# A change to a kernel

A Trainium2 kernel in raw Bass. Each change is traced through the code before it is run; then its result is given, and at the end why.

## The inputs

From the reference program:

~~~python
kernel_name = 'mk_adj_resnorm_d1_adj_r2_5933f7'
_drawn_inputs = setup_inputs
def setup_inputs(seed: int=0):
    np.random.seed(seed)
    _w = jnp.asarray
    def _rec_inputs():
        import jax
        import jax.numpy as jnp
        _gk = jax.random.key(seed)
        x = -0.0001538 + 1 * jax.random.normal(jax.random.fold_in(_gk, 1), (8, 1024, 384), jnp.float32)
        _a = jax.random.bernoulli(jax.random.fold_in(_gk, 2), 0.0078125, (8, 1024, 1024))
        _a = jnp.logical_or(_a, jnp.eye(1024, dtype=bool))
        adj = _a
        return (x, adj)
    x, adj = _rec_inputs()
    def _L0_gnn_setup():
        import jax, jax.numpy as jnp
        import numpy as np
        B, S, H = (4, 1024, 384)
        NUM_HEADS = 6
        HEAD_SIZE = H // NUM_HEADS
        NEG = -9000000000000000.0
        def _heads(x):
            b, s, _ = x.shape
            return x.reshape(b, s, NUM_HEADS, HEAD_SIZE).transpose(0, 2, 1, 3)
        key = jax.random.key(seed)
        ks = jax.random.split(key, 10)
        seq_inputs = jax.random.normal(ks[0], (B, S, H), dtype=jnp.float32)
        gm = jax.random.randint(ks[1], (B, S, S), 0, 2) > 0
        graph_mask = gm | jnp.eye(S, dtype=bool)[None]
        sc = 1.0 / np.sqrt(H)
        Wq = jax.random.normal(ks[2], (H, H), dtype=jnp.float32) * sc
        bq = jnp.zeros((H,), dtype=jnp.float32)
        Wk = jax.random.normal(ks[3], (H, H), dtype=jnp.float32) * sc
        bk = jnp.zeros((H,), dtype=jnp.float32)
        Wv = jax.random.normal(ks[4], (H, H), dtype=jnp.float32) * sc
        bv = jnp.zeros((H,), dtype=jnp.float32)
        Wf = jax.random.normal(ks[5], (H, H), dtype=jnp.float32) * sc
        bf = jnp.zeros((H,), dtype=jnp.float32)
        return {'seq_inputs': seq_inputs, 'Wq': Wq, 'bq': bq, 'Wk': Wk, 'bk': bk, 'Wv': Wv, 'bv': bv, 'Wf': Wf, 'bf': bf, 'graph_mask': graph_mask}
    _L0_gnn_all = _L0_gnn_setup()
    _L0_gnn_in = {k: v for k, v in _L0_gnn_all.items() if k in ('Wq', 'bq', 'Wk', 'bk', 'Wv', 'bv', 'Wf', 'bf')}
    del _L0_gnn_all
    return {'x': x, 'adj': adj, 'L0_gnn_Wq': _L0_gnn_in['Wq'], 'L0_gnn_bq': _L0_gnn_in['bq'], 'L0_gnn_Wk': _L0_gnn_in['Wk'], 'L0_gnn_bk': _L0_gnn_in['bk'], 'L0_gnn_Wv': _L0_gnn_in['Wv'], 'L0_gnn_bv': _L0_gnn_in['bv'], 'L0_gnn_Wf': _L0_gnn_in['Wf'], 'L0_gnn_bf': _L0_gnn_in['bf']}
def setup_inputs(seed=0):
    import zlib
    import numpy as np
    out = dict(_drawn_inputs(seed))
    spreads = {'L0_gnn_bq': (0.0, 0.1),
     'L0_gnn_bk': (0.0, 0.1),
     'L0_gnn_bv': (0.0, 0.1),
     'L0_gnn_bf': (0.0, 0.1)}
    factors = {}
    for name, (base, spread) in spreads.items():
        noise = np.random.default_rng([zlib.crc32(name.encode()), seed]).standard_normal(out[name].shape)
        drawn = base * np.exp(spread * noise) if base else spread * noise
        out[name] = jnp.asarray(drawn.astype(out[name].dtype))
    for name, factor in factors.items():
        out[name] = (out[name] * factor).astype(out[name].dtype)
    return out
~~~

## The kernel

This version passes the check below. Parts that the changes do not touch are left out, as marked.

~~~python
from contextlib import ExitStack
import concourse.bass as bass
from concourse import mybir
F32 = mybir.dt.float32
F32R = mybir.dt.float32r
U8 = mybir.dt.uint8
ALU = mybir.AluOpType
ACT = mybir.ActivationFunctionType
P = 128
NEG = 9.0e15
EPS = 1e-5
HUGE = 3.0e38
HEADS = 6
def first_jobs():
    stacks = [("k", 0, s) for s in range(4)] + [("q", 0, 0)]
    stacks += [("k", 1, s) for s in range(4)] + [("q", 1, 0)]
    stacks += [("k", 2, s) for s in range(4)] + [("q", 2, 0)]
    jobs = stacks[:7]
    for tile, stack in enumerate(stacks[7:]):
        jobs += [("v", tile, 0), stack]
    return jobs
def batch_steps(units, with_next):
    steps = []
    for t in range(units):
        steps.append(("scores", t))
        if t >= 2:
            steps.append(("turn", t - 2))
        steps.append(("exp", t))
        if t >= 6:
            steps.append(("mix", (t - 6) // 4, (t - 6) % 4))
        if t % 4 == 1 and t >= 5:
            steps.append(("denominators", (t - 5) // 4))
        if t % 4 == 2 and t >= 6:
            steps.append(("spread", (t - 6) // 4))
        if t % 4 == 1 and t >= 9:
            steps.append(("context", (t - 9) // 4))
        if t % 4 == 2 and 6 <= t <= 38:
            n = (t - 6) // 4
            steps.append(("job", ("q", n % 3, 1 + n // 3)))
        if t >= 20 and (t - 20) % 12 < 2:
            steps.append(("project", (t - 20) // 12, (t - 20) % 12))
        if t >= 22 and (t - 22) % 12 == 0:
            steps.append(("deviation", (t - 22) // 12))
        if t >= 23 and (t - 23) % 12 == 0:
            steps.append(("normalise", (t - 23) // 12))
        if 8 <= t < 12:
            steps.append(("residual", t - 8))
        if t == 12 and with_next:
            steps.append(("load x",))
        if t % 12 >= 10 and (t < 40 or with_next):
            steps.append(("mask", t // 12 + 1, t % 12 - 10))
        if with_next and 39 <= t < 47:
            steps.append(("job", ("x", t - 39, 0)))
    pairs = units // 4
    jobs = [("job", j) for j in first_jobs()] if with_next else []
    steps += [("turn", units - 2), ("mix", pairs - 2, 2)] + jobs[:2]
    steps += [("turn", units - 1), ("mix", pairs - 2, 3), ("context", pairs - 2)] + jobs[2:4]
    steps += [("denominators", pairs - 1), ("mix", pairs - 1, 0)] + jobs[4:5]
    steps += [("spread", pairs - 1), ("mix", pairs - 1, 1)] + jobs[5:6]
    steps += [("mix", pairs - 1, 2)] + jobs[6:7]
    steps += [("mix", pairs - 1, 3), ("context", pairs - 1)] + jobs[7:11]
    steps += [("project", 3, 0), ("project", 3, 1)] + jobs[11:13]
    steps += [("deviation", 3)] + jobs[13:14] + [("normalise", 3)] + jobs[14:]
    return steps
def graph_attention(nc, x, adj, wq, bq, wk, bk, wv, bv, wf, bf, out):
    BATCH, S, H = x.shape
    FT = H // P
    TT = S // P
    HS = H // HEADS
    GQ = 2 * P
    UNITS = HEADS * TT
    PAIRS = UNITS // 4
    assert (S, H, HS, FT) == (1024, 384, 64, 3)
    SCALE = -1.0 / 8.0
    first = first_jobs()
    start_jobs = [("x", n, 0) for n in range(TT)] + first
    loop_jobs = [("q", n % 3, 1 + n // 3) for n in range(9)] + start_jobs
    start_stacks = [j for j in start_jobs if j[0] in "kq"]
    loop_stacks = [j for j in loop_jobs if j[0] in "kq"]
    start_splits = [j for j in start_jobs if j[0] != "v"]
    loop_splits = [j for j in loop_jobs if j[0] != "v"]
    COPIES = {"k": 4, "q": 8}
# ... lines 83 to 85 left out
    spread_dram = nc.dram_tensor("spread_dram", [2, 4, P], F32, kind="Internal").ap()
    with ExitStack() as ctx:
        def sb(name, shape, dt):
            return ctx.enter_context(nc.sbuf_tensor(name, shape, dt))
        def sem(name):
            return ctx.enter_context(nc.semaphore(name))
        k_stack = sb("k_stack", [P, HEADS, S], F32R)
        q_home = sb("q_home", [P, HEADS, GQ], F32R)
        q_swap = sb("q_swap", [P, HEADS, GQ], F32R)
        v_all = sb("v_all", [P, TT, H], F32)
# ... lines 96 to 105 left out
        part_hi = sb("part_hi", [P, 2, GQ], F32R)
        part_lo = sb("part_lo", [P, 2, GQ], F32R)
        context = sb("context", [P, GQ], F32)
# ... lines 109 to 113 left out
        bias_qk = sb("bias_qk", [P, 2, FT], F32)
        bv_rows = sb("bv_rows", [P, H], F32)
# ... lines 116 to 122 left out
        deviation = sb("deviation", [P, 2], F32)
        inv_dev = sb("inv_dev", [P, 2], F32)
        score_ps = ctx.enter_context(nc.psum_tensor("score_ps", [P, 2, S], F32))
        turn_ps = ctx.enter_context(nc.psum_tensor("turn_ps", [P, 2, 4, P], F32))
        context_ps = ctx.enter_context(nc.psum_tensor("context_ps", [P, 512], F32))
        misc_ps = ctx.enter_context(nc.psum_tensor("misc_ps", [P, 512], F32))
        weight_raw = prob_t[:].rearrange("p a b c d -> p (a b c d)")[:, 0:4 * FT * H].rearrange(
            "p (w t h) -> p w t h", w=4, t=FT)
        weights_in = sem("weights_in")
        biases_in = sem("biases_in")
        bias_scaled = sem("bias_scaled")
        weights_hi_done = sem("weights_hi_done")
        weights_done = sem("weights_done")
# ... lines 136 to 141 left out
        masked = sem("masked")
# ... lines 143 to 153 left out
        hi_done = sem("hi_done")
        job_out = sem("job_out")
        stacked = [sem(f"stacked{i}") for i in range(2)]
# ... lines 157 to 168 left out
        def jobs_through(b, job, per=(start_jobs, loop_jobs)):
            before, loop = per
            if b is None:
                return before.index(job) + 1
            return b * len(loop) + (len(before) + loop.index(job) + 1)
        def copies_through(b, job, slot):
            def total(jobs, offset):
                return sum(16 * COPIES[j[0]] for n, j in enumerate(jobs) if (n + offset) % 2 == slot)
            if b is None:
                return total(start_stacks[:start_stacks.index(job) + 1], 0)
            n = len(start_stacks)
            return b * total(loop_stacks, n) + (
                total(start_stacks, 0) + total(loop_stacks[:loop_stacks.index(job) + 1], n))
        def stack_slot(b, job):
            n = start_stacks.index(job) if b is None else len(start_stacks) + loop_stacks.index(job)
            return n % 2
        def wait_part_slot(eng, b, job):
            jobs = start_stacks if b is None else loop_stacks
            n, slot = jobs.index(job), stack_slot(b, job)
            if n >= 2:
                eng.wait_ge(stacked[slot], copies_through(b, jobs[n - 2], slot))
            elif b is not None:
                eng.wait_ge(stacked[slot], first_copies(b, start_stacks[-1], slot))
        def first_jobs_through(b, job):
            return b * len(loop_jobs) + (start_jobs.index(job) + 1)
        def first_copies(b, job, slot):
            def total(jobs):
                return sum(16 * COPIES[j[0]] for n, j in jobs)
            in_slot = [(n, j) for n, j in enumerate(start_stacks) if n % 2 == slot]
            begun = total((n, j) for n, j in in_slot if n <= start_stacks.index(job))
            each = total(in_slot) + total((n, j) for n, j in enumerate(loop_stacks[:9])
                                          if (n + len(start_stacks)) % 2 == slot)
            return b * each + begun
        def job_bank(job, width=GQ):
            if job in first:
                k = first.index(job)
                return score_ps[:, (k % 4) // 2, (k % 2) * 512:(k % 2) * 512 + width]
            return misc_ps[:, 0:width]
        block = ctx.enter_context(nc.Block())
        @block.sync
        def _(sp):
            for w, src in enumerate((wq, wk, wv, wf)):
                sp.dma_start(weight_raw[:, w], src.rearrange("(t p) n -> p t n", p=P)).then_inc(weights_in, 16)
            sp.dma_start(x_in[:], x_tiles[0]).then_inc(x_loaded, 16)
            for n, src in enumerate((bq, bk)):
                sp.dma_start(bias_raw[:, n, :], src.rearrange("(t p) -> p t", p=P),
                             allow_slow_non_contiguous=True).then_inc(biases_in, 16)
            sp.dma_start(bv_rows[:], bv.partition_broadcast(P)).then_inc(biases_in, 16)
            sp.dma_start(bf_rows[:], bf.partition_broadcast(P)).then_inc(biases_in, 16)
            for qt in range(2):
                sp.dma_start(adj_in[:, qt, :], adj_rows[qt * P:(qt + 1) * P, :]).then_inc(adj_loaded[qt], 16)
            for g in range(4):
                sp.sem_inc(stored[g], 16)
            def stack(b, job):
                sp.wait_ge(job_out, jobs_through(b, job))
                kind, pair, piece = job
                slot = stack_slot(b, job)
                a, c = 2 * pair, 2 * pair + 1
                if kind == "k":
                    cols = slice(piece * GQ, (piece + 1) * GQ)
                    lay = [(k_stack, cols, part_hi, part_lo)]
                else:
                    cols = slice(0, GQ)
                    lay = [(q_home, cols, part_hi, part_lo), (q_swap, cols, part_lo, part_hi)]
                for dst, at, own, other in lay:
                    for to, head, src, rows in ((0, a, own, 0), (64, a, other, 0),
                                                (64, c, own, 64), (0, c, other, 64)):
                        sp.dma_start(dst[to:to + 64, head, at].bitcast(F32),
                                     src[rows:rows + 64, slot, :].bitcast(F32)).then_inc(stacked[slot], 16)
            def body(b, with_next):
                for step in batch_steps(UNITS, with_next):
                    kind = step[0]
                    if kind == "job" and step[1][0] in "kq":
                        stack(b, step[1])
                    elif kind == "denominators":
                        pair = step[1]
                        sp.wait_ge(inv_done, b * PAIRS + (pair + 1))
                        sp.wait_ge(context_done, b * PAIRS + (pair + 1))
                        sp.dma_start(spread_dram[pair % 2].rearrange("c p -> p c"), inv_sum[:, pair % 2, :],
                                     allow_slow_non_contiguous=True).then_inc(spread_out[pair % 2], 16)
                    elif kind == "spread":
                        pair = step[1]
                        sp.wait_ge(spread_out[pair % 2], b * (8 * PAIRS) + 16 * (pair // 2 + 1))
                        for head in range(2):
                            src = spread_dram[pair % 2, 2 * head:2 * head + 2, :].rearrange("c p -> (c p)")
                            sp.dma_start(inv_rows[64 * head:64 * head + 64, pair % 2, :],
                                         src.partition_broadcast(64)).then_inc(spread_in[pair % 2], 16)
                    elif kind == "mask":
                        group, qt = step[1:]
                        if not with_next and group == 3:
                            continue
                        sp.wait_ge(mask_done, b * 8 + (2 * group + qt + 1))
                        sp.dma_start(adj_in[:, qt, :],
                                     adj_rows[bass.ds(b * S + ((group + 1) * GQ + qt * P), P), :]
                                     ).then_inc(adj_loaded[qt], 16)
                    elif kind == "load x":
                        sp.wait_ge(res_done, b * TT + TT)
                        sp.dma_start(x_in[:], x_tiles[b + 1]).then_inc(x_loaded, 16)
                    elif kind == "normalise":
                        group = step[1]
                        sp.wait_ge(normalised, b * TT + 2 * (group + 1))
                        sp.dma_start(out_tiles[b, :, 2 * group:2 * group + 2, :],
                                     res[:, 2 * group:2 * group + 2, :]).then_inc(stored[group], 16)
            sp.wait_ge(mask_done, 2)
            for qt in range(2):
                sp.dma_start(adj_in[:, qt, :],
                             adj_rows[GQ + qt * P:GQ + (qt + 1) * P, :]).then_inc(adj_loaded[qt], 16)
            for job in start_stacks:
                stack(None, job)
# ... lines 278 to 280 left out
            for g in range(4):
                sp.wait_ge(stored[g], 16 * (BATCH + 1))
        @block.tensor
        def _(pe):
# ... lines 285 to 287 left out
            def three_products(dst, pieces):
                for t, (left_hi, left_lo, right_hi, right_lo) in enumerate(pieces):
                    pe.matmul(dst, left_hi, right_hi, start=(t == 0), stop=False)
                    pe.matmul(dst, left_hi, right_lo, start=False, stop=False)
                    last = pe.matmul(dst, left_lo, right_hi, start=False, stop=(t == FT - 1))
                return last
            def wait_misc(b, last_job, sums):
                if last_job is not None:
                    pe.wait_ge(job_out, last_job)
                if b is not None:
                    pe.wait_ge(sum_done, b * TT + (sums + 1))
            def transpose_x(b, tile, last_job, sums):
                if tile == 0:
                    pe.wait_ge(x_loaded, 16 if b is None else b * 16 + 32)
                wait_misc(b, last_job, sums)
                for t in range(FT):
                    last = pe.transpose(misc_ps[:, t * P:(t + 1) * P], x_in[:, tile, t * P:(t + 1) * P], ident[:])
                last.then_inc(job_done, 1)
            def wait_score_bank(b, job):
                k = first.index(job)
                if k == 0:
                    pe.wait_ge(job_out, jobs_through(b, ("x", TT - 1, 0)))
                if k >= 4:
                    pe.wait_ge(job_out, jobs_through(b, first[k - 4]))
                elif b is not None:
                    pe.wait_ge(masked, b * UNITS + (UNITS + 1 + k // 2))
                return score_ps[:, (k % 4) // 2, (k % 2) * 512:(k % 2) * 512 + 512]
            def project_qk(dst, kind, pair, piece):
                w = 1 if kind == "k" else 0
                feat = slice(pair * P, (pair + 1) * P)
                tok = slice(piece * GQ, (piece + 1) * GQ)
                three_products(dst[:, 0:GQ], [
                    (weight_hi[:, w, t, feat], weight_lo[:, w, t, feat], xt_hi[:, t, tok], xt_lo[:, t, tok])
                    for t in range(FT)]).then_inc(job_done, 1)
            def project_v(dst, tile):
                tok = slice(tile * P, (tile + 1) * P)
                three_products(dst[:, 0:H], [
                    (xt_hi[:, t, tok], xt_lo[:, t, tok], weight_hi[:, 2, t, :], weight_lo[:, 2, t, :])
                    for t in range(FT)]).then_inc(job_done, 1)
            def first_job(b, job):
                dst = wait_score_bank(b, job)
                if job[0] == "v":
                    project_v(dst, job[1])
                else:
                    project_qk(dst, *job)
            def body(b, with_next):
                sums = 0
                misc_job = first_jobs_through(b, start_jobs[-1])
                for step in batch_steps(UNITS, with_next):
                    kind = step[0]
                    if kind == "scores":
                        t = step[1]
                        group, pair, head, qt = t // 12, t % 12 // 4, t % 2, t % 4 // 2
                        h = 2 * pair + head
                        pe.wait_ge(masked, b * UNITS + (t + 1))
                        if t < 2:
                            pe.wait_ge(job_out, first_jobs_through(b, first[21 + t]))
                        if t % 4 == 0 and group == 0:
                            for slot in range(2):
                                pe.wait_ge(stacked[slot], first_copies(b, ("q", pair, 0), slot))
                        elif t % 4 == 0:
                            slot = stack_slot(b, ("q", pair, group))
                            pe.wait_ge(stacked[slot], copies_through(b, ("q", pair, group), slot))
# ... lines 351 to 357 left out
                    elif kind == "turn":
                        u = step[1]
                        pe.wait_ge(exp_done, b * UNITS + (u + 1))
                        for half in range(2):
                            pe.wait_ge(copied[half], b * UNITS + (u + 1))
                            for i in range(4):
                                kt = 4 * half + i
                                last = pe.transpose(turn_ps[:, half, i, :], prob[:, u % 3, kt * P:(kt + 1) * P],
                                                    ident[:])
                            last.then_inc(turned[half], 1)
                    elif kind == "mix":
                        pair, chunk = step[1:]
                        if chunk == 0:
                            if pair == 0:
                                pe.wait_ge(job_out, first_jobs_through(b, ("v", TT - 1, 0)))
                            for half in range(2):
                                pe.wait_ge(copied[half], b * UNITS + (4 * pair + 5))
                            pe.wait_ge(context_done, b * PAIRS + (pair + 2))
                        for kt in (2 * chunk, 2 * chunk + 1):
                            for head in range(2):
# ... lines 378 to 381 left out
                        if chunk == 3:
                            last.then_inc(mixed, 1)
                    elif kind == "job":
                        job = step[1]
# ... lines 386 to 388 left out
                        elif job in first:
                            first_job(b, job)
                        else:
                            wait_misc(b, misc_job, sums)
                            project_qk(misc_ps, *job)
                            misc_job = jobs_through(b, job)
                    elif kind == "project":
# ... lines 396 to 403 left out
                        sums += 1
            pe.wait_ge(ident_done, 1)
            for tile in range(TT):
                transpose_x(None, tile, tile or None, 0)
            pe.wait_ge(weights_done, 4)
            for job in first:
                first_job(None, job)
# ... lines 411 to 414 left out
        def _(act):
            act.sem_inc(copied[0], 1)
            def high_part(b, job):
                kind, n, piece = job
                act.wait_ge(job_done, jobs_through(b, job))
                if kind == "x":
                    src = misc_ps[:, 0:H].rearrange("p (t q) -> p t q", t=FT)
                    nc.scalar.activation(xt_hi[:, :, n * P:(n + 1) * P], src, ACT.Copy).then_inc(hi_done, 1)
                    return
                wait_part_slot(act, b, job)
                w = 1 if kind == "k" else 0
                nc.scalar.activation(part_hi[:, stack_slot(b, job), :], job_bank(job), ACT.Identity,
                                     bias=bias_qk[:, w, n:n + 1]).then_inc(hi_done, 1)
            def body(b, with_next):
                for step in batch_steps(UNITS, with_next):
                    kind = step[0]
                    if kind == "turn":
                        u = step[1]
                        pair, head, qt = u // 4, u % 2, u % 4 // 2
                        if u % 4 == 0:
                            act.wait_ge(mixed, b * PAIRS + (pair + 1))
                        act.wait_ge(turned[0], b * UNITS + (u + 1))
                        nc.scalar.activation(prob_t[:, pair % 2, head, 0:4, qt * P:(qt + 1) * P],
                                             turn_ps[:, 0], ACT.Copy).then_inc(copied[0], 1)
                    elif kind == "exp":
                        t = step[1]
                        col = 2 * (t % 2) + t % 4 // 2
                        act.wait_ge(masked, b * UNITS + (t + 3))
                        nc.scalar.activation(prob[:, t % 3, :], prob[:, t % 3, :], ACT.Exp, scale=-1.0,
                                             bias=row_min[:, t % 4:t % 4 + 1],
                                             accum_out=row_sum[:, t // 4 % 2, col:col + 1]).then_inc(exp_done, 1)
                    elif kind == "job" and step[1][0] != "v":
                        high_part(b, step[1])
                    elif kind == "context":
                        pair = step[1]
                        act.wait_ge(context_done, b * PAIRS + (pair + 3))
                        if pair % 3 == 0:
                            act.wait_ge(projected, b * TT + (2 * (pair // 3) + 1))
                        nc.scalar.activation(context_hi[:, pair % 3, :], context[:],
                                             ACT.Copy).then_inc(context_hi_done, 1)
                    elif kind == "deviation":
                        act.wait_ge(var_done, b * 4 + (step[1] + 1))
                        nc.scalar.activation(deviation[:], var_eps[:], ACT.Sqrt).then_inc(deviation_done, 1)
            act.wait_ge(weights_in, 64)
            for w in range(4):
                nc.scalar.activation(weight_hi[:, w], weight_raw[:, w], ACT.Copy,
                                     scale=SCALE if w == 0 else 1.0).then_inc(weights_hi_done, 1)
            act.wait_ge(bias_scaled, 2)
            for job in start_splits:
                high_part(None, job)
            with act.Fori(0, BATCH - 1) as b:
                body(b, True)
            body(BATCH - 1, False)
        @block.vector
        def _(dve):
# ... lines 470 to 473 left out
            def job_result(b, job):
                kind, n, piece = job
                if kind == "v":
                    dve.wait_ge(job_done, jobs_through(b, job))
                    nc.vector.tensor_tensor(v_all[:, n, :], job_bank(job, H), bv_rows[:], ALU.add).then_inc(job_out, 1)
                    return
                dve.wait_ge(hi_done, jobs_through(b, job, (start_splits, loop_splits)))
                if kind == "x":
                    tok = slice(n * P, (n + 1) * P)
                    src = misc_ps[:, 0:H].rearrange("p (t q) -> p t q", t=FT)
                    nc.vector.tensor_tensor(xt_lo[:, :, tok], src, xt_hi[:, :, tok], ALU.subtract).then_inc(job_out, 1)
                    return
                w, slot = (1 if kind == "k" else 0), stack_slot(b, job)
                nc.vector.scalar_tensor_tensor(out=part_lo[:, slot, :], in0=job_bank(job),
                                               scalar=bias_qk[:, w, n:n + 1], in1=part_hi[:, slot, :],
                                               op0=ALU.add, op1=ALU.subtract).then_inc(job_out, 1)
            def body(b, with_next):
                for step in batch_steps(UNITS, with_next):
# ... lines 492 to 540 left out
                    elif kind == "normalise":
# ... lines 542 to 545 left out
                        for tile in range(2):
                            n = 2 * group + tile
                            nc.vector.tensor_scalar(res[:, n, :], res[:, n, :], mean_var[:, tile, 0:1],
                                                    inv_dev[:, tile:tile + 1], ALU.subtract,
                                                    ALU.mult).then_inc(normalised, 1)
            dve.wait_ge(biases_in, 64)
            nc.vector.tensor_scalar(bias_qk[:, 0, :], bias_raw[:, 0, :], SCALE, None, ALU.mult).then_inc(bias_scaled, 1)
            nc.vector.tensor_copy(bias_qk[:, 1, :], bias_raw[:, 1, :]).then_inc(bias_scaled, 1)
            for w in range(4):
                dve.wait_ge(weights_hi_done, w + 1)
                nc.vector.scalar_tensor_tensor(out=weight_lo[:, w], in0=weight_raw[:, w],
                                               scalar=SCALE if w == 0 else 1.0, in1=weight_hi[:, w],
                                               op0=ALU.mult, op1=ALU.subtract).then_inc(weights_done, 1)
            dve.wait_ge(bias_scaled, 2)
            for job in start_jobs:
                job_result(None, job)
# ... lines 562 to 565 left out
        def _(pool):
            pool.sem_inc(context_lo_done, 1)
            def make_mask(qt):
                nc.gpsimd.tensor_scalar(mask[:, qt, :], adj_in[:, qt, :], -NEG, NEG, ALU.mult,
                                        ALU.add).then_inc(mask_done, 1)
            def body(b, with_next):
                for step in batch_steps(UNITS, with_next):
                    kind = step[0]
                    if kind == "mask":
                        group, qt = step[1:]
                        pool.wait_ge(adj_loaded[qt], b * 64 + 16 * (group + 1))
                        pool.wait_ge(masked, b * UNITS + (12 * (group - 1) + 12 + 2 * qt))
                        pool.sem_inc(pool_waited, 1)
                        make_mask(qt)
                    elif kind == "residual":
                        g = step[1]
                        pool.wait_ge(x_loaded, b * 16 + 16)
                        pool.wait_ge(stored[g], b * 16 + 16)
                        for n in (2 * g, 2 * g + 1):
                            nc.gpsimd.tensor_tensor(res[:, n, :], x_in[:, n, :], bf_rows[:],
                                                    ALU.add).then_inc(res_done, 1)
                    elif kind == "context":
                        pair = step[1]
                        pool.wait_ge(context_hi_done, b * PAIRS + (pair + 1))
                        nc.gpsimd.tensor_tensor(context_lo[:, pair % 3, :], context[:], context_hi[:, pair % 3, :],
                                                ALU.subtract).then_inc(context_lo_done, 1)
            nc.gpsimd.memset(ident[:], 0.0).then_inc(ident_clear, 1)
            pool.wait_ge(ident_clear, 1)
            nc.gpsimd.affine_select(out=ident[:], in_=ident[:], compare_op=ALU.not_equal, fill=1.0, base=0,
                                    pattern=[[-1, P]], channel_multiplier=1).then_inc(ident_done, 1)
            for qt in range(2):
                pool.wait_ge(adj_loaded[qt], 16)
                make_mask(qt)
            pool.wait_ge(biases_in, 64)
            with pool.Fori(0, BATCH - 1) as b:
                body(b, True)
            body(BATCH - 1, False)
_INS = ["x", "adj", "L0_gnn_Wq", "L0_gnn_bq", "L0_gnn_Wk", "L0_gnn_bk", "L0_gnn_Wv", "L0_gnn_bv", "L0_gnn_Wf",
        "L0_gnn_bf"]
def kernel(**inputs):
# ... lines 606 to 610 left out
    for name in _INS:
        a = _np.ascontiguousarray(inputs[name])
        arrays[f"in_{name}_dram"] = a
        args.append(nc.dram_tensor(f"in_{name}_dram", a.shape, mybir.dt.from_np(a.dtype), kind="ExternalInput").ap())
    out = nc.dram_tensor("out_0_dram", inputs["x"].shape, F32, kind="ExternalOutput").ap()
# ... lines 616 to 618 left out
~~~

## The check

Each version is built for the chip and then run in the instruction-level simulator with its race detector on. The run must end, and the outputs must be finite and agree with the reference within bounds. A version can fail by a data race, a semaphore race, a deadlock, NaN or inf, wrong values, a read of memory that it has not written, or a refusal by the build. The simulator fills memory that was never written with NaN and refuses most reads of bytes that still belong to an earlier tile. The race detector takes semaphore waits and drains, with what follows from them, as order. Queue order serves between TensorE's matmuls and transposes, except in the row-tile case below; on another engine it does not order a compute instruction's write after an earlier compute instruction's read, whatever the distance. It also counts as data races, when nothing orders them, two engines on one PSUM bank and 32-partition quadrant, reads included; two matmuls from different row tiles of one tiling mode into one bank and quadrant; and two Pool instructions in which different Q7 cores both read or both write the same 16 partitions, the cores being counted from each operand's start partition. A wait on an engine's compute instruction covers its earlier compute instructions. Most reads of SBUF or PSUM bytes last written under another tensor's name are refused, padding included.

## Change 1, to the kernel above

~~~diff
--- before.py
+++ after.py
@@ -12,13 +12,7 @@
 HUGE = 3.0e38
 HEADS = 6
 def first_jobs():
-    stacks = [("k", 0, s) for s in range(4)] + [("q", 0, 0)]
-    stacks += [("k", 1, s) for s in range(4)] + [("q", 1, 0)]
-    stacks += [("k", 2, s) for s in range(4)] + [("q", 2, 0)]
-    jobs = stacks[:7]
-    for tile, stack in enumerate(stacks[7:]):
-        jobs += [("v", tile, 0), stack]
-    return jobs
+    return [job for pair in range(3) for job in (("k", pair, 0), ("k", pair, 1), ("q", pair, 0))]
 def batch_steps(units, with_next):
     steps = []
     for t in range(units):
@@ -26,8 +20,10 @@
         if t >= 2:
             steps.append(("turn", t - 2))
         steps.append(("exp", t))
-        if t >= 6:
-            steps.append(("mix", (t - 6) // 4, (t - 6) % 4))
+        if t < 6:
+            steps += [("job", ("v", tile, 0)) for tile in ((0, 1), (2, 3), (4,), (5,), (6,), (7,))[t]]
+        if t >= 7 and t % 2 == 1:
+            steps.append(("mix", (t - 7) // 4, (t - 7) % 4 // 2))
         if t % 4 == 1 and t >= 5:
             steps.append(("denominators", (t - 5) // 4))
         if t % 4 == 2 and t >= 6:
@@ -37,12 +33,12 @@
         if t % 4 == 2 and 6 <= t <= 38:
             n = (t - 6) // 4
             steps.append(("job", ("q", n % 3, 1 + n // 3)))
-        if t >= 20 and (t - 20) % 12 < 2:
-            steps.append(("project", (t - 20) // 12, (t - 20) % 12))
-        if t >= 22 and (t - 22) % 12 == 0:
-            steps.append(("deviation", (t - 22) // 12))
+        if t >= 20 and (t - 20) % 12 in (0, 2):
+            steps.append(("project", (t - 20) // 12, (t - 20) % 12 // 2))
         if t >= 23 and (t - 23) % 12 == 0:
-            steps.append(("normalise", (t - 23) // 12))
+            steps.append(("deviation", (t - 23) // 12))
+        if t >= 24 and (t - 24) % 12 == 0:
+            steps.append(("normalise", (t - 24) // 12))
         if 8 <= t < 12:
             steps.append(("residual", t - 8))
         if t == 12 and with_next:
@@ -51,16 +47,15 @@
             steps.append(("mask", t // 12 + 1, t % 12 - 10))
         if with_next and 39 <= t < 47:
             steps.append(("job", ("x", t - 39, 0)))
-    pairs = units // 4
     jobs = [("job", j) for j in first_jobs()] if with_next else []
-    steps += [("turn", units - 2), ("mix", pairs - 2, 2)] + jobs[:2]
-    steps += [("turn", units - 1), ("mix", pairs - 2, 3), ("context", pairs - 2)] + jobs[2:4]
-    steps += [("denominators", pairs - 1), ("mix", pairs - 1, 0)] + jobs[4:5]
-    steps += [("spread", pairs - 1), ("mix", pairs - 1, 1)] + jobs[5:6]
-    steps += [("mix", pairs - 1, 2)] + jobs[6:7]
-    steps += [("mix", pairs - 1, 3), ("context", pairs - 1)] + jobs[7:11]
-    steps += [("project", 3, 0), ("project", 3, 1)] + jobs[11:13]
-    steps += [("deviation", 3)] + jobs[13:14] + [("normalise", 3)] + jobs[14:]
+    last = units // 4 - 1
+    steps += [("turn", units - 2)] + jobs[:1] + [("turn", units - 1), ("mix", last - 1, 1)]
+    steps += [("denominators", last), ("context", last - 1)] + jobs[1:2]
+    steps += [("spread", last), ("mix", last, 0)] + jobs[2:4]
+    steps += [("mix", last, 1), ("context", last)] + jobs[4:6]
+    steps += [("normalise", 2)]
+    steps += [("project", 3, 0), ("project", 3, 1)] + jobs[6:]
+    steps += [("deviation", 3), ("normalise", 3)]
     return steps
 def graph_attention(nc, x, adj, wq, bq, wk, bk, wv, bv, wf, bf, out):
     BATCH, S, H = x.shape
@@ -74,12 +69,8 @@
     SCALE = -1.0 / 8.0
     first = first_jobs()
     start_jobs = [("x", n, 0) for n in range(TT)] + first
-    loop_jobs = [("q", n % 3, 1 + n // 3) for n in range(9)] + start_jobs
-    start_stacks = [j for j in start_jobs if j[0] in "kq"]
-    loop_stacks = [j for j in loop_jobs if j[0] in "kq"]
-    start_splits = [j for j in start_jobs if j[0] != "v"]
+    loop_jobs = [("v", n, 0) for n in range(TT)] + [("q", n % 3, 1 + n // 3) for n in range(9)] + start_jobs
     loop_splits = [j for j in loop_jobs if j[0] != "v"]
-    COPIES = {"k": 4, "q": 8}
     x_tiles = x.rearrange("b (t p) h -> b p t h", p=P)
     out_tiles = out.rearrange("b (t p) h -> b p t h", p=P)
     adj_rows = adj.rearrange("b s k -> (b s) k")
@@ -103,8 +94,6 @@
         mask = sb("mask", [P, 2, S], F32)
         prob = sb("prob", [P, 3, S], F32)
         prob_t = sb("prob_t", [P, 2, 2, TT, GQ], F32)
-        part_hi = sb("part_hi", [P, 2, GQ], F32R)
-        part_lo = sb("part_lo", [P, 2, GQ], F32R)
         context = sb("context", [P, GQ], F32)
         context_hi = sb("context_hi", [P, FT, GQ], F32R)
         context_lo = sb("context_lo", [P, FT, GQ], F32R)
@@ -128,7 +117,7 @@
         misc_ps = ctx.enter_context(nc.psum_tensor("misc_ps", [P, 512], F32))
         weight_raw = prob_t[:].rearrange("p a b c d -> p (a b c d)")[:, 0:4 * FT * H].rearrange(
             "p (w t h) -> p w t h", w=4, t=FT)
-        weights_in = sem("weights_in")
+        weights_in = [sem(f"weights_in{w}") for w in range(4)]
         biases_in = sem("biases_in")
         bias_scaled = sem("bias_scaled")
         weights_hi_done = sem("weights_hi_done")
@@ -153,7 +142,7 @@
         job_done = sem("job_done")
         hi_done = sem("hi_done")
         job_out = sem("job_out")
-        stacked = [sem(f"stacked{i}") for i in range(2)]
+        q_swapped = [sem(f"q_swapped{pair}") for pair in range(3)]
         projected = sem("projected")
         res_done = sem("res_done")
         sum_done = sem("sum_done")
@@ -166,50 +155,35 @@
         dve_waited = sem("dve_waited")
         pool_waited = sem("pool_waited")
         stored = [sem(f"stored{g}") for g in range(4)]
-        def jobs_through(b, job, per=(start_jobs, loop_jobs)):
-            before, loop = per
+        def jobs_through(b, job, before=start_jobs, loop=loop_jobs):
             if b is None:
                 return before.index(job) + 1
             return b * len(loop) + (len(before) + loop.index(job) + 1)
-        def copies_through(b, job, slot):
-            def total(jobs, offset):
-                return sum(16 * COPIES[j[0]] for n, j in enumerate(jobs) if (n + offset) % 2 == slot)
-            if b is None:
-                return total(start_stacks[:start_stacks.index(job) + 1], 0)
-            n = len(start_stacks)
-            return b * total(loop_stacks, n) + (
-                total(start_stacks, 0) + total(loop_stacks[:loop_stacks.index(job) + 1], n))
-        def stack_slot(b, job):
-            n = start_stacks.index(job) if b is None else len(start_stacks) + loop_stacks.index(job)
-            return n % 2
-        def wait_part_slot(eng, b, job):
-            jobs = start_stacks if b is None else loop_stacks
-            n, slot = jobs.index(job), stack_slot(b, job)
-            if n >= 2:
-                eng.wait_ge(stacked[slot], copies_through(b, jobs[n - 2], slot))
-            elif b is not None:
-                eng.wait_ge(stacked[slot], first_copies(b, start_stacks[-1], slot))
+        def splits_through(b, job):
+            return jobs_through(b, job, start_jobs, loop_splits)
         def first_jobs_through(b, job):
             return b * len(loop_jobs) + (start_jobs.index(job) + 1)
-        def first_copies(b, job, slot):
-            def total(jobs):
-                return sum(16 * COPIES[j[0]] for n, j in jobs)
-            in_slot = [(n, j) for n, j in enumerate(start_stacks) if n % 2 == slot]
-            begun = total((n, j) for n, j in in_slot if n <= start_stacks.index(job))
-            each = total(in_slot) + total((n, j) for n, j in enumerate(loop_stacks[:9])
-                                          if (n + len(start_stacks)) % 2 == slot)
-            return b * each + begun
-        def job_bank(job, width=GQ):
+        def score_bank(job):
+            return (first.index(job) + 3) % 4
+        def job_bank(job):
             if job in first:
-                k = first.index(job)
-                return score_ps[:, (k % 4) // 2, (k % 2) * 512:(k % 2) * 512 + width]
-            return misc_ps[:, 0:width]
+                bank = score_bank(job)
+                return score_ps[:, bank // 2, (bank % 2) * 512:(bank % 2) * 512 + 512]
+            return misc_ps[:]
+        def job_parts(job):
+            kind, pair, piece = job
+            if kind == "k":
+                width, cols, stack = 512, slice(piece * 512, piece * 512 + 512), k_stack
+            else:
+                width, cols, stack = GQ, slice(0, GQ), q_home
+            upper, lower = slice(0, 64), slice(64, P)
+            return width, stack, cols, ((2 * pair, upper, lower), (2 * pair + 1, lower, upper))
         block = ctx.enter_context(nc.Block())
         @block.sync
         def _(sp):
-            for w, src in enumerate((wq, wk, wv, wf)):
-                sp.dma_start(weight_raw[:, w], src.rearrange("(t p) n -> p t n", p=P)).then_inc(weights_in, 16)
             sp.dma_start(x_in[:], x_tiles[0]).then_inc(x_loaded, 16)
+            for w, src in ((1, wk), (0, wq), (2, wv), (3, wf)):
+                sp.dma_start(weight_raw[:, w], src.rearrange("(t p) n -> p t n", p=P)).then_inc(weights_in[w], 16)
             for n, src in enumerate((bq, bk)):
                 sp.dma_start(bias_raw[:, n, :], src.rearrange("(t p) -> p t", p=P),
                              allow_slow_non_contiguous=True).then_inc(biases_in, 16)
@@ -219,27 +193,18 @@
                 sp.dma_start(adj_in[:, qt, :], adj_rows[qt * P:(qt + 1) * P, :]).then_inc(adj_loaded[qt], 16)
             for g in range(4):
                 sp.sem_inc(stored[g], 16)
-            def stack(b, job):
+            def swap_q(b, job):
+                pair = job[1]
                 sp.wait_ge(job_out, jobs_through(b, job))
-                kind, pair, piece = job
-                slot = stack_slot(b, job)
-                a, c = 2 * pair, 2 * pair + 1
-                if kind == "k":
-                    cols = slice(piece * GQ, (piece + 1) * GQ)
-                    lay = [(k_stack, cols, part_hi, part_lo)]
-                else:
-                    cols = slice(0, GQ)
-                    lay = [(q_home, cols, part_hi, part_lo), (q_swap, cols, part_lo, part_hi)]
-                for dst, at, own, other in lay:
-                    for to, head, src, rows in ((0, a, own, 0), (64, a, other, 0),
-                                                (64, c, own, 64), (0, c, other, 64)):
-                        sp.dma_start(dst[to:to + 64, head, at].bitcast(F32),
-                                     src[rows:rows + 64, slot, :].bitcast(F32)).then_inc(stacked[slot], 16)
+                for to, at in ((0, 64), (64, 0)):
+                    sp.dma_start(q_swap[to:to + 64, 2 * pair:2 * pair + 2, :].bitcast(F32),
+                                 q_home[at:at + 64, 2 * pair:2 * pair + 2, :].bitcast(F32)
+                                 ).then_inc(q_swapped[pair], 16)
             def body(b, with_next):
                 for step in batch_steps(UNITS, with_next):
                     kind = step[0]
-                    if kind == "job" and step[1][0] in "kq":
-                        stack(b, step[1])
+                    if kind == "job" and step[1][0] == "q":
+                        swap_q(b, step[1])
                     elif kind == "denominators":
                         pair = step[1]
                         sp.wait_ge(inv_done, b * PAIRS + (pair + 1))
@@ -273,8 +238,8 @@
             for qt in range(2):
                 sp.dma_start(adj_in[:, qt, :],
                              adj_rows[GQ + qt * P:GQ + (qt + 1) * P, :]).then_inc(adj_loaded[qt], 16)
-            for job in start_stacks:
-                stack(None, job)
+            for pair in range(3):
+                swap_q(None, ("q", pair, 0))
             with sp.Fori(0, BATCH - 1) as b:
                 body(b, True)
             body(BATCH - 1, False)
@@ -310,26 +275,19 @@
                 if k >= 4:
                     pe.wait_ge(job_out, jobs_through(b, first[k - 4]))
                 elif b is not None:
-                    pe.wait_ge(masked, b * UNITS + (UNITS + 1 + k // 2))
-                return score_ps[:, (k % 4) // 2, (k % 2) * 512:(k % 2) * 512 + 512]
-            def project_qk(dst, kind, pair, piece):
-                w = 1 if kind == "k" else 0
+                    pe.wait_ge(masked, b * UNITS + (UNITS + 1 + score_bank(job) // 2))
+            def project_qk(kind, pair, piece):
+                w, width = (1, 512) if kind == "k" else (0, GQ)
                 feat = slice(pair * P, (pair + 1) * P)
-                tok = slice(piece * GQ, (piece + 1) * GQ)
-                three_products(dst[:, 0:GQ], [
+                tok = slice(piece * width, (piece + 1) * width)
+                three_products(job_bank((kind, pair, piece))[:, 0:width], [
                     (weight_hi[:, w, t, feat], weight_lo[:, w, t, feat], xt_hi[:, t, tok], xt_lo[:, t, tok])
                     for t in range(FT)]).then_inc(job_done, 1)
-            def project_v(dst, tile):
+            def project_v(tile):
                 tok = slice(tile * P, (tile + 1) * P)
-                three_products(dst[:, 0:H], [
+                three_products(misc_ps[:, 0:H], [
                     (xt_hi[:, t, tok], xt_lo[:, t, tok], weight_hi[:, 2, t, :], weight_lo[:, 2, t, :])
                     for t in range(FT)]).then_inc(job_done, 1)
-            def first_job(b, job):
-                dst = wait_score_bank(b, job)
-                if job[0] == "v":
-                    project_v(dst, job[1])
-                else:
-                    project_qk(dst, *job)
             def body(b, with_next):
                 sums = 0
                 misc_job = first_jobs_through(b, start_jobs[-1])
@@ -341,13 +299,9 @@
                         h = 2 * pair + head
                         pe.wait_ge(masked, b * UNITS + (t + 1))
                         if t < 2:
-                            pe.wait_ge(job_out, first_jobs_through(b, first[21 + t]))
-                        if t % 4 == 0 and group == 0:
-                            for slot in range(2):
-                                pe.wait_ge(stacked[slot], first_copies(b, ("q", pair, 0), slot))
-                        elif t % 4 == 0:
-                            slot = stack_slot(b, ("q", pair, group))
-                            pe.wait_ge(stacked[slot], copies_through(b, ("q", pair, group), slot))
+                            pe.wait_ge(job_out, first_jobs_through(b, first[6 + 2 * t]))
+                        if t % 4 == 0:
+                            pe.wait_ge(q_swapped[pair], b * 128 + 32 * (group + 1))
                         q = slice(qt * P, (qt + 1) * P)
                         for n, q_stack in enumerate((q_home, q_swap)):
                             for half in range(2):
@@ -369,17 +323,17 @@
                         pair, chunk = step[1:]
                         if chunk == 0:
                             if pair == 0:
-                                pe.wait_ge(job_out, first_jobs_through(b, ("v", TT - 1, 0)))
+                                pe.wait_ge(job_out, jobs_through(b, ("v", TT - 1, 0)))
                             for half in range(2):
                                 pe.wait_ge(copied[half], b * UNITS + (4 * pair + 5))
                             pe.wait_ge(context_done, b * PAIRS + (pair + 2))
-                        for kt in (2 * chunk, 2 * chunk + 1):
+                        for kt in range(4 * chunk, 4 * chunk + 4):
                             for head in range(2):
                                 col = (2 * (pair % 3) + head) * HS
                                 last = pe.matmul(context_ps[64 * head:64 * head + 64, 0:GQ],
                                                  v_all[:, kt, col:col + HS], prob_t[:, pair % 2, head, kt, :],
                                                  start=(kt == 0), stop=(kt == TT - 1))
-                        if chunk == 3:
+                        if chunk == 1:
                             last.then_inc(mixed, 1)
                     elif kind == "job":
                         job = step[1]
@@ -387,10 +341,14 @@
                             transpose_x(b, job[1], misc_job, sums)
                             misc_job = jobs_through(b, job)
                         elif job in first:
-                            first_job(b, job)
+                            wait_score_bank(b, job)
+                            project_qk(*job)
                         else:
                             wait_misc(b, misc_job, sums)
-                            project_qk(misc_ps, *job)
+                            if job[0] == "v":
+                                project_v(job[1])
+                            else:
+                                project_qk(*job)
                             misc_job = jobs_through(b, job)
                     elif kind == "project":
                         group, tile = step[1:]
@@ -405,9 +363,11 @@
             pe.wait_ge(ident_done, 1)
             for tile in range(TT):
                 transpose_x(None, tile, tile or None, 0)
+            for job in first:
+                pe.wait_ge(weights_done, 1 if job[0] == "k" else 2)
+                wait_score_bank(None, job)
+                project_qk(*job)
             pe.wait_ge(weights_done, 4)
-            for job in first:
-                first_job(None, job)
             with pe.Fori(0, BATCH - 1) as b:
                 body(b, True)
             body(BATCH - 1, False)
@@ -421,10 +381,11 @@
                     src = misc_ps[:, 0:H].rearrange("p (t q) -> p t q", t=FT)
                     nc.scalar.activation(xt_hi[:, :, n * P:(n + 1) * P], src, ACT.Copy).then_inc(hi_done, 1)
                     return
-                wait_part_slot(act, b, job)
-                w = 1 if kind == "k" else 0
-                nc.scalar.activation(part_hi[:, stack_slot(b, job), :], job_bank(job), ACT.Identity,
-                                     bias=bias_qk[:, w, n:n + 1]).then_inc(hi_done, 1)
+                width, stack, cols, heads = job_parts(job)
+                for head, rows, _ in heads:
+                    last = nc.scalar.activation(stack[rows, head, cols], job_bank(job)[rows, 0:width], ACT.Identity,
+                                                bias=bias_qk[rows, 1 if kind == "k" else 0, n:n + 1])
+                last.then_inc(hi_done, 1)
             def body(b, with_next):
                 for step in batch_steps(UNITS, with_next):
                     kind = step[0]
@@ -455,12 +416,12 @@
                     elif kind == "deviation":
                         act.wait_ge(var_done, b * 4 + (step[1] + 1))
                         nc.scalar.activation(deviation[:], var_eps[:], ACT.Sqrt).then_inc(deviation_done, 1)
-            act.wait_ge(weights_in, 64)
-            for w in range(4):
+            for w in (1, 0, 2, 3):
+                act.wait_ge(weights_in[w], 16)
                 nc.scalar.activation(weight_hi[:, w], weight_raw[:, w], ACT.Copy,
                                      scale=SCALE if w == 0 else 1.0).then_inc(weights_hi_done, 1)
             act.wait_ge(bias_scaled, 2)
-            for job in start_splits:
+            for job in start_jobs:
                 high_part(None, job)
             with act.Fori(0, BATCH - 1) as b:
                 body(b, True)
@@ -475,18 +436,21 @@
                 kind, n, piece = job
                 if kind == "v":
                     dve.wait_ge(job_done, jobs_through(b, job))
-                    nc.vector.tensor_tensor(v_all[:, n, :], job_bank(job, H), bv_rows[:], ALU.add).then_inc(job_out, 1)
+                    nc.vector.tensor_tensor(v_all[:, n, :], misc_ps[:, 0:H], bv_rows[:], ALU.add).then_inc(job_out, 1)
                     return
-                dve.wait_ge(hi_done, jobs_through(b, job, (start_splits, loop_splits)))
+                dve.wait_ge(hi_done, splits_through(b, job))
                 if kind == "x":
                     tok = slice(n * P, (n + 1) * P)
                     src = misc_ps[:, 0:H].rearrange("p (t q) -> p t q", t=FT)
                     nc.vector.tensor_tensor(xt_lo[:, :, tok], src, xt_hi[:, :, tok], ALU.subtract).then_inc(job_out, 1)
                     return
-                w, slot = (1 if kind == "k" else 0), stack_slot(b, job)
-                nc.vector.scalar_tensor_tensor(out=part_lo[:, slot, :], in0=job_bank(job),
-                                               scalar=bias_qk[:, w, n:n + 1], in1=part_hi[:, slot, :],
-                                               op0=ALU.add, op1=ALU.subtract).then_inc(job_out, 1)
+                width, stack, cols, heads = job_parts(job)
+                for head, rows, other in heads:
+                    last = nc.vector.scalar_tensor_tensor(
+                        out=stack[other, head, cols], in0=job_bank(job)[rows, 0:width],
+                        scalar=bias_qk[rows, 1 if kind == "k" else 0, n:n + 1], in1=stack[rows, head, cols],
+                        op0=ALU.add, op1=ALU.subtract)
+                last.then_inc(job_out, 1)
             def body(b, with_next):
                 for step in batch_steps(UNITS, with_next):
                     kind = step[0]
@@ -551,8 +515,8 @@
             dve.wait_ge(biases_in, 64)
             nc.vector.tensor_scalar(bias_qk[:, 0, :], bias_raw[:, 0, :], SCALE, None, ALU.mult).then_inc(bias_scaled, 1)
             nc.vector.tensor_copy(bias_qk[:, 1, :], bias_raw[:, 1, :]).then_inc(bias_scaled, 1)
-            for w in range(4):
-                dve.wait_ge(weights_hi_done, w + 1)
+            for n, w in enumerate((1, 0, 2, 3)):
+                dve.wait_ge(weights_hi_done, n + 1)
                 nc.vector.scalar_tensor_tensor(out=weight_lo[:, w], in0=weight_raw[:, w],
                                                scalar=SCALE if w == 0 else 1.0, in1=weight_hi[:, w],
                                                op0=ALU.mult, op1=ALU.subtract).then_inc(weights_done, 1)
~~~

### Trace

1. The hunks, in order.
- `first_jobs`: nine jobs, k pieces of 512 tokens and q; v leaves.
- `batch_steps`: v jobs at t<6; "mix" in two halves at odd t≥7; "project" at offsets 0 and 2 from 20; "deviation" at 23, "normalise" at 24; new tail.
- `loop_jobs`: 8 v, 9 q, 8 x, 9 first.
- `part_hi`/`part_lo` go; `weights_in` becomes four semaphores; `stacked` becomes `q_swapped[3]`.
- Helpers: `score_bank`, `job_bank`, `job_parts`, `splits_through`.
- SP: load order, `swap_q`.
- PE: score-bank waits, `project_qk`, `project_v` into `misc_ps`, the scores waits, two-chunk mix, weight waits.
- ACT and DVE: weight order, half-partition writes straight into `k_stack`/`q_home`.

2. Are the job counts consistent? The start does 8+9 = 17 jobs, the loop 34. Steps emit v0..v7 (t=0..5), q (t=6..38), x (t=39..46), first (tail), which is `loop_jobs` order. `hi_done` counts 17 at the start and 26 per trip, since `loop_splits` drops v. Both agree with the loops on PE and ACT.

3. Do the score banks close? `(index+3)%4` gives banks 3,0,1,2,3,0,1,2,3. Job 0 (bank 3, slot 1) waits for `masked` at UNITS+2, which is unit 47 given the initial 2 implied by `exp`'s `t + 3`; jobs 1 and 2 wait UNITS+1. Next trip, t=0 uses slot 0, last held by index 6, and waits `first[6]`; t=1 uses slot 1, last held by index 8, and waits `first[8]`. Closed by `first[6 + 2 * t]`.

4. Is the new operand layout right and legal? For head 2p, ACT writes rows 0:64 with the high part, and DVE writes rows 64:128 with the low part from bank rows 0:64. The old layout put `own` at 0 and `other` at 64: the same. For head 2p+1 the halves exchange, also as before. `q_swap` is `q_home` with halves exchanged for both heads, matching the old `part_lo, part_hi` order. The DVE op has one PSUM tensor input, and its SBUF tensor and scalar start on the same quadrant; the Trainium skill's VectorE page places the hazard with two SBUF inputs in different quadrants, which is absent. A k job fills 512 fp32, exactly one bank.

5. Can `q_home` be overwritten while the swap DMA or scores read it? Scores at t=0 wait `q_swapped[0]` ≥ 32; q(0,1) is issued by PE at t=6, after scores 0..3, and ACT writes only after its `job_done`. The PE wait covers the DMA and PE order covers the matmuls. A trip adds four swaps of 32, so `b * 128 + 32 * (group + 1)` is exact: 32, 64, 96, 128.

6. Weights: the order (1,0,2,3) makes `weights_done` 1 mean k and 2 mean q; PE waits for 4 before v and wf are used. `weight_raw` is a view of `prob_t`, whose first write follows `turned`, behind that same wait. Closed.

7. Mix: t=7 gives (0,0), t=9 (0,1), t=47 (10,0); the tail gives (10,1), (11,0), (11,1). The turn of unit 8 at t=10 needs mix 0, whose last half is at t=9, so PE has issued it earlier. v7 (t=5) precedes mix (0,0). Context p at t=4p+9 follows its mix half.

8. Does moving "project" interact with ACT's context wait? ACT in "context" has `if pair % 3 == 0: act.wait_ge(projected, b * TT + (2 * (pair // 3) + 1))`. Pair 0 on trip 0 asks for 1 with nothing projected; an initial increment of 1 fits, though its line is not printed. Pair 3 then asks for 3: both projections of group 0. That is also what the data needs, since context 3 rewrites slot 0 of `context_hi`, which both tiles of project 0 should read.

9. Context 3 comes at t=21, since (21-9)//4 = 3. Formerly project (0,1) was also at t=21; now it is at t=22. Is a one-step lag harmless? PE passes t=21 without ACT's context 3. At t=22, scores wait for `masked` of unit 20, which is done; turn 20 needs exp 20 and the copies of turn 19, all ahead of context 3 on ACT and DVE. So scores and turn pass.

10. The next PE step at t=22 is a job: `t % 4 == 2 and 6 <= t <= 38` gives n=4, ("q", 1, 2), appended before "project". PE runs `wait_misc` (the sum of project (0,0) at t=20 is done), writes `misc_ps`, increments `job_done`, and sets `misc_job = jobs_through(b, job)` = 17+13 = 30 for b=0.

11. Who drains that job? DVE's `job_result` waits `hi_done` ≥ 17+5 = 22. The 22nd increment is ACT's `high_part` at t=22. ACT is in order and still at t=21, waiting for `projected` ≥ 3. So `job_out` stays at 29.

12. Does project (0,1) wait for `job_out` 30? Its lines are left out. `wait_misc` pairs `job_out` with `sum_done`, and `sums` is counted in the project branch, so projections share `misc_ps`; the other seven banks are taken by scores, turns and context. Reusing that bank needs q(1,2) drained first. With that wait the circle is: ACT context 3 needs project (0,1); that needs `job_out` 30; that needs ACT's q(1,2), queued behind context 3. Neither side can advance.

13. Was the circle present earlier? Projects at 20 and 21 came before the q job at t=22, and the last misc job then was q at t=18, handled by ACT before t=21. So no. Group 1 repeats the new pattern: context 6 at t=33, q at t=34 (n=7), then project (1,1) at t=34.

14. Weighing: counts, layouts, banks and weight order hold. The reordered project is behind a q job that ACT cannot reach, on every schedule, at t=22 of the first trip. Only the unseen project lines leave doubt; without their wait a PSUM race would take its place. The expected first failure is a deadlock among ACT, PE and DVE.

Verdict before the run: it deadlocks (chance of passing: 5 in 100).

### Result

The version deadlocked.

~~~text
DeadlockException: Deadlock detected!
simulate(): machine quiescent with 9 timeline(s) still parked — deadlock:
  Core 0: PE waits for DVE, DVE waits for ACT, ACT waits for PE.
  The program has branches, so an instruction said to be still to come may never run.
  Core 0: PE is stuck at I-1310 (EventSemaphore, just before kernel.py:255): job_out (Sem132) is 29 and must be >= 30. DVE I-4490 (TensorTensor, kernel.py:439) adds 1 on each pass of its loop, and DVE is stuck in that loop at I-4789; 50 more instructions would add to it.
  Core 0: DVE is stuck at I-4789 (TensorScalarPtr, kernel.py:449): hi_done (Sem131) is 21 and must be >= 22. ACT I-3679 (Activation, kernel.py:386) adds 1 on each pass of its loop, and ACT is stuck in that loop at I-3811; 34 more instructions would add to it.
  Core 0: ACT is stuck at I-3811 (Activation, kernel.py:414): projected (Sem136) is 2 and must be >= 3. PE I-1249 (Matmult, kernel.py:257) adds 1 on each pass of its loop, and PE is stuck in that loop at I-1310; 15 more instructions would add to it.
  Core 0: SP is stuck at I-189 (DMACopy, kernel.py:200): job_out (Sem132) is 29 and must be >= 30. DVE I-4490 (TensorTensor, kernel.py:439) adds 1 on each pass of its loop, and DVE is stuck in that loop at I-4789; 50 more instructions would ad
~~~

## Trying a fix

Steps 10 to 12 found it: PE at 29 of 30 `job_out` is project (0,1) behind q(1,2), DVE at 21 of 22 `hi_done` lacks ACT's half, and ACT at 2 of 3 `projected` is context 3. Offset 2 is the fault. The message's SP line is cut.

~~~diff
--- before.py
+++ after.py
@@ -34,6 +34,6 @@
             n = (t - 6) // 4
             steps.append(("job", ("q", n % 3, 1 + n // 3)))
-        if t >= 20 and (t - 20) % 12 in (0, 2):
-            steps.append(("project", (t - 20) // 12, (t - 20) % 12 // 2))
+        if t >= 20 and (t - 20) % 12 < 2:
+            steps.append(("project", (t - 20) // 12, (t - 20) % 12))
         if t >= 23 and (t - 23) % 12 == 0:
             steps.append(("deviation", (t - 23) // 12))
~~~

At t=21, 33 and 45 the second project again precedes the next `misc_ps` job. Merely moving it ahead of q at t=22 would leave group 2 stuck: ("x", 6, 0) at t=45 lies behind context 9 and before project (2,1). Counts and the later "deviation" and "normalise" stay. The main risk is a fault in the half-partition writes or the new tail that the deadlock hid. Chance of passing: 85 in 100.

The patched version passed the check.

The run confirms that restoring offsets 0 and 1 removes the circle, and shows no second fault behind it; the patched version was not run on a chip. The patch cures the fault and adds no wait. It gives up the two-step spacing of the projections in groups 0 to 2 and keeps "deviation", "normalise" and the two-part mix as changed. The forecast's claim about group 2 was not run alone.

## Why change 1 failed

The Trainium skill's architecture page says that each engine has its own instruction stream and that engines synchronise only through semaphores. An in-order engine parked at a wait therefore cannot drain a job queued behind it. Before the change the second projection came in the same step as the context that waits for it, ahead of the next `misc_ps` job, so PE could reach it while ACT waited. A chip would hang too, because the circle consists of the program's own semaphore waits.

The trace in hindsight. Steps 9 to 12 decided it, and they hold. Step 13 names the repeat in group 1; group 2 has it too, on the trips with a next batch, with an x job in place of the q job.

Step 8 inferred an initial increment of 1 on `projected` from an unprinted line; the message's value after one projection agrees with it. Step 12 inferred, from left-out project lines, that a projection waits for the last job in `misc_ps`; PE parked on `job_out` supports that. The alternative in step 14, a PSUM race if that wait were absent, is thereby set aside. The first run ended at the deadlock, but the patched version passed with the layouts, banks and weight order that steps 2 to 6 closed.

To carry over. When a change moves steps in a schedule that several in-order engines share, list for each moved step the engine waits that need it and the jobs now ahead of it. Check that neither the moved step nor a step ahead of it on its engine waits, directly or through another engine, for work that is queued behind one of those waits.
